# A change to a kernel

A Trainium2 kernel in raw Bass. Each change is traced through the code before it is run; then its result is given, and at the end why.

## The inputs

From the reference program:

~~~python
kernel_name = 'mk_conv_attn_hybrid_d4_conv_nhwc128_c0e06e'
~~~

The reference program's inputs, by name, type and shape:

~~~text
x: float32 [4, 64, 64, 128]
L0_conv_w_qkv: float32 [128, 384]
L0_conv_b_qkv: float32 [384]
L0_conv_w_dw: float32 [384, 1, 3, 3]
L0_conv_b_dw: float32 [384]
L0_conv_pconv_off_w: float32 [4, 32, 32, 3, 3]
L0_conv_w_off: float32 [4, 18, 128]
L0_conv_b_off: float32 [4, 18]
L0_conv_pconv_mask_w: float32 [32, 32, 3, 3]
L0_conv_w_mask: float32 [9, 128]
L0_conv_b_mask: float32 [9]
L0_conv_w_proj: float32 [128, 128]
L0_conv_b_proj: float32 [128]
L1_conv_w_qkv: float32 [128, 384]
L1_conv_w_out: float32 [128, 128]
L1_conv_b_out: float32 [128]
L1_conv_ln_scale: float32 [128]
L2_attn_Wq: float32 [128, 128]
L2_attn_bq: float32 [128]
L2_attn_Wk: float32 [128, 128]
L2_attn_bk: float32 [128]
L2_attn_Wv: float32 [128, 128]
L2_attn_bv: float32 [128]
L2_ffn_gate_w: float32 [64, 128]
L2_ffn_gate_b: float32 [64]
L2_ffn_weight1: float32 [64, 129, 512]
L2_ffn_weight2: float32 [64, 513, 128]
L3_attn_W: float32 [384, 128]
L3_attn_b: float32 [384]
L3_ffn_sigma: float32 [16]
L3_ffn_phi: float32 [4096, 16]
L3_ffn_M_u: float32 [4, 3, 128, 128]
L3_ffn_M_phi_plus: float32 [4, 16, 128, 128]
L3_ffn_M_phi_minus: float32 [4, 16, 128, 128]
L3_ffn_log_weights: float32 [4]
L3_ffn_gumbel: float32 [4]
~~~

## The kernel

This version passes the check below. Parts that the changes do not touch are left out, as marked.

~~~python
from contextlib import ExitStack
import numpy as np
import concourse.bass as bass
from concourse import mybir
F32 = mybir.dt.float32
F32R = mybir.dt.float32r
U32 = mybir.dt.uint32
I32 = mybir.dt.int32
ALU = mybir.AluOpType
ACT = mybir.ActivationFunctionType
AX = mybir.AxisListType.X
P = 128
BATCH, H, W, C = 4, 64, 64, 128
N = H * W
NT = N // P
GROUPS, HC, TAPS = 4, 32, 9
GT = GROUPS * TAPS
CORNERS = 4
TH = H + 1
REC = CORNERS * 2 * HC
PH = H + 2
NG = N // 512
OFFS = 2 * GT + TAPS
QUERY = GT + GT * CORNERS
META = QUERY + C
SIZES = 4
FILTERS, LAGS = 16, 3
CH = 64
FREQ = 64
def bcast(row, n):
    return row.unsqueeze(0).broadcast_to([n, row.shape[0]])
class Stage:
# ... lines 33 to 45 left out
    def sb(self, name, shape, dt=F32):
        return self.ctx.enter_context(self.nc.sbuf_tensor(f"{self.name}_{name}", shape, dt))
    def psum(self, name, shape):
        return self.ctx.enter_context(self.nc.psum_tensor(f"{self.name}_{name}", shape, F32))
    def sem(self, name):
        self.sems.append(self.nc.alloc_semaphore(f"{self.name}_{name}"))
        return self.sems[-1]
class Chain:
    def __init__(self, eng, sem, gate, base=0):
        self.eng, self.sem, self.gate, self.base, self.n = eng, sem, gate, base, 0
# ... lines 56 to 102 left out
def first_layers(nc, A, x, x_chan, records, meta, mid, out):
    AHEAD = 4
# ... lines 105 to 108 left out
    with ExitStack() as ctx:
        st = Stage(nc, ctx, "l01")
# ... lines 111 to 116 left out
        a_chan = area[:, R1:R1 + N]
        k_img, q_img = area[:, R1:R1 + N], area[:, R2:R2 + N]
        pads = [area[:, R3 + i * PH * PH:R3 + (i + 1) * PH * PH].rearrange("p (a b) -> p a b", b=PH) for i in range(3)]
# ... lines 120 to 131 left out
        wq_s = st.sb("wq", [P, 3 * C])
# ... lines 133 to 190 left out
        a_chan0 = rec[:, 2:4, :, :].rearrange("p r k d -> p (r k d)")[:, N:2 * N]
# ... lines 192 to 203 left out
        s_first = st.sem("first")
        s_edge0 = st.sem("edge0")
        s_edge1 = st.sem("edge1")
        a_x = st.sem("a_x")
        a_job = st.sem("a_job")
        a_act = st.sem("a_act")
# ... lines 210 to 217 left out
        a_dw = st.sem("a_dw")
        a_shift = st.sem("a_shift")
        a_form = st.sem("a_form")
        a_eff = st.sem("a_eff")
        a_blk = st.sem("a_blk")
        a_diag = st.sem("a_diag")
        a_qtop = st.sem("a_qtop")
        a_point = st.sem("a_point")
        a_sig = st.sem("a_sig")
        a_meta = st.sem("a_meta")
        a_qst = st.sem("a_qst")
        a_mst = st.sem("a_mst")
        a_rec = st.sem("a_rec")
        a_dve = st.sem("a_dve")
        s_row = [st.sem(f"row{i}") for i in range(AHEAD)]
# ... lines 233 to 271 left out
        TOP, BOTTOM = (0, H // 2), (H // 2, H)
# ... lines 273 to 300 left out
        def acted(b):
            return b * PA + (VF if b else 0)
# ... lines 303 to 308 left out
        def after(jobs, kind, at=NG - 1):
# ... lines 310 to 315 left out
        FIRST = {kind: min(n for n, j in enumerate(lj) if j[0] == kind) for kind, _, _ in lj}
# ... lines 317 to 329 left out
        block = ctx.enter_context(nc.Block())
        SHIFTS = ((0, 0, H), (1, 0, H), (2, 0, H))
        Y = H // 2 - 1
        SHIFTS_TOP = ((0, 0, Y), (1, 0, Y), (2, 0, Y))
        SHIFTS_ACT, SHIFTS_SP = ((0, Y, H), (2, Y, H - Y // 2)), ((1, Y, H), (2, H - Y // 2, H))
        def shift(eng, pieces):
            image = q_img[0:HC, :].rearrange("p (a b) -> p a b", b=W)
            for j, y0, y1 in pieces:
                lost = max(0, j - 1)
                eng.dma_start(pads[0][HC * j:HC * j + HC, 1 + y0:1 + y1, 1 - j + lost:1 - j + W], image[:, y0:y1, lost:W]).then_inc(a_shift, 16)
        def window(f, g, t):
            return pads[f][:, 8 * g + t // 3:8 * g + t // 3 + 8, t % 3:t % 3 + W]
        @block.sync
# ... lines 343 to 359 stand in the diff
                    if b == 2 and slot in (1, 2, 3):
                        keep(1, slot)
                    if slot == 17:
                        if b == 0:
                            for i, rows in enumerate((TOP, BOTTOM)):
# ... lines 365 to 367 left out
                        sp.wait_ge(a_dw, b * 3 + 1)
                        shift(sp, SHIFTS if b else SHIFTS_SP)
# ... lines 370 to 375 stand in the diff
                        sp.dma_start(meta[b:b + 1, t0:NT, :, 0:GT].rearrange("o t p m -> (o p) t m"), index[:, t0:NT, :]).then_inc(a_mst, 16)
                        sp.dma_start(meta[b:b + 1, t0:NT, :, GT:QUERY].rearrange("o t p m -> (o p) t m"), weight[:, t0:NT, :]).then_inc(a_mst, 16)
# ... lines 378 to 381 left out
            def keep(b, part, rows=(0, H)):
                half, dy = part // 2, part % 2
                kept = kv_t if b else kv_t0
                y0, y1 = rows
                for g in range(GROUPS):
                    x0 = 1 + HC * half
                    dst = cells_of(b)[g, 1 - dy + y0:1 - dy + y1, x0:x0 + HC, dy, :].rearrange("y x d -> x y d")
                    src = kept[HC * g:HC * g + HC, 2 * y0 + half:2 * y1:2, :, :].rearrange("p y a d -> p y (a d)")
                    sp.dma_start(dst, src).then_inc(a_rec, 16)
            def linear(b):
                for slot in range(LG):
                    if slot == 0:
                        for i in range(2):
                            sp.wait_ge(s_done[i], 16 * (NT // 2) * (b + 1))
                        if b + 2 < BATCH:
                            sp.wait_ge(a_act, acted(b + 3))
# ... lines 398 to 402 left out
                        sp.dma_start(w_s, A["l1_w_qkv"].rearrange("c (f d) -> c f d", d=C)).then_inc(l_x, 16)
                        sp.dma_start(wo_s, A["l1_w_out"]).then_inc(l_x, 16)
                        sp.dma_start(ls_s, bcast(A["l1_ln_scale"], P)).then_inc(l_x, 16)
                        sp.dma_start(bl_s, A["l1_b_out"].broadcast_to([P, C])).then_inc(l_x, 16)
# ... lines 407 to 413 left out
            first = points(0)
            next(first)
            for dst, src in ((gm_s, A["gmean"]), (bq_s, A["l0_b_qkv"]), (bd_s, A["l0_b_dw"])):
                sp.dma_start(dst[:, :], src).then_inc(s_first, 16)
            sp.dma_start(wd_s[:, :, :], A["l0_w_dw"].rearrange("(f p) k -> p f k", p=P)).then_inc(s_first, 16)
            for dst, src in ((id_s, A["ident"]), (cx_s, A["cx"]), (base_s, A["base"]), (cy_s, A["cy"]), (ct_s, A["ctile"])):
                sp.dma_start(dst[:, :], src).then_inc(s_const, 16)
            sp.dma_start(bo_s[:, 0:2 * GT], bcast(A["l0_b_off"], P)).then_inc(s_const, 16)
# ... lines 422 to 497 left out
        def _(pe):
            pe.wait_ge(s_first, FIRSTS)
            def points(b):
                done_act, done_offs, pj = acted(b), b * NG, plan(b)
                for slot in range(PG):
# ... lines 503 to 510 left out
                    if slot == 3:
                        pe.wait_ge(a_x, loaded(b))
# ... lines 513 to 519 left out
                    for n, (kind, at, own) in enumerate(pj):
# ... lines 521 to 523 left out
                        if n >= NB:
                            if pj[n - NB][0] == "offs":
                                pe.wait_ge(a_offs, done_offs + n - NB + 1 - taken(pj, n - NB + 1))
                            else:
                                pe.wait_ge(a_act, done_act + taken(pj, n - NB + 1))
                        elif b in (1, 2):
                            pe.wait_ge(a_offs, done_offs)
                        if kind == "qkv":
# ... lines 532 to 534 left out
                            last = pe.matmul(bank[:, :], wn_s[:, f * P:f * P + P], (a_chan if b else a_chan0)[:, g * 512:g * 512 + 512], start=True, stop=True)
                        if kind == "vf":
                            if at == 0:
                                pe.wait_ge(a_diag, TAPS)
                            pe.wait_ge(a_act, NG + at + 2)
                            for t in range(TAPS):
                                last = pe.matmul(bank[:, :], taps[t], window(2, at, t), start=t == 0, stop=t == TAPS - 1)
                        if kind == "qt":
                            if at == 0 and b == 0:
                                pe.wait_ge(a_qtop, 1)
                            if at == int(b == 0):
                                pe.wait_ge(a_dw, b * 3 + 1)
                            for t in range(4):
                                i = 4 * at + t
                                last = pe.transpose(bank[:, t * P:t * P + P], q_img[:, i * P:i * P + P], id_s[:, :])
                        if kind == "offc":
                            if at == 0 and b == 0:
                                pe.wait_ge(a_shift, 48)
                                pe.wait_ge(a_eff, 1)
                            if at == int(b == 0):
                                pe.wait_ge(a_shift, b * 48 + 112)
                            o = bank[0:OFFS, :]
                            for dy in range(3):
                                pe.matmul(o, we_s[:, dy, :], pads[0][0:3 * HC, 8 * at + dy:8 * at + dy + 8, 0:W], start=dy == 0, stop=False)
                            last = pe.matmul(o, wc_s[:, :], q_img[:, at * 512:at * 512 + 512], start=False, stop=True)
                        if kind == "offs":
                            pe.wait_ge(a_act, done_act + taken(pj, after(pj, "offc", at)))
# ... lines 562 to 643 left out
        @block.scalar
        def _(act):
            def points(b):
                pj = plan(b)
                for slot in range(PG):
                    if slot == 4:
                        act.wait_ge(a_var, b + 1)
                        act.activation(sc[:, 2:3], sc[:, 4:5], ACT.Sqrt).then_inc(a_std, 1)
                    if slot == 8 and b == 0:
                        act.wait_ge(a_form, 1)
                        act.activation(we_s[:, :, :].rearrange("p d k -> p (d k)"), effect, ACT.Copy).then_inc(a_eff, 1)
                    if slot == 15 and b == 0:
                        act.wait_ge(a_qtop, 1)
                        shift(act, SHIFTS_TOP)
                    if slot == 18 and b == 0:
                        act.wait_ge(a_point, 1)
                        act.activation(off[:, 0:AHEAD, 2 * GT:OFFS], off[:, 0:AHEAD, 2 * GT:OFFS], ACT.Sigmoid).then_inc(a_sig, 1)
                        act.wait_ge(a_dw, 1)
                        shift(act, SHIFTS_ACT)
                    if slot == 36:
                        t0 = 0 if b else AHEAD
                        act.wait_ge(a_point, signed(b, NT))
                        act.activation(off[:, t0:NT, 2 * GT:OFFS], off[:, t0:NT, 2 * GT:OFFS], ACT.Sigmoid).then_inc(a_sig, 1)
                    for n, (kind, at, own) in enumerate(pj):
# ... lines 668 to 671 left out
                        if kind == "qkv":
# ... lines 673 to 675 left out
                            ins = act.activation(pads[f][:, 1 + 8 * g:9 + 8 * g, 1:1 + W], bank[:, :].rearrange("p (a b) -> p a b", b=W),
                                                 ACT.Identity, bias=bn_s[:, f:f + 1])
                        if kind == "qt":
                            if at == 0 and b == 0:
                                for t in range(AHEAD):
                                    act.activation(row[t][:, QUERY:META], bank[:, t * P:t * P + P], ACT.Copy, scale=-float(HC) ** -0.5)
# ... lines 682 to 691 left out
                        ins.then_inc(a_act, 1)
# ... lines 693 to 762 left out
        def _(dve):
            dve.wait_ge(s_first, FIRSTS)
            step_a = Chain(dve, a_dve, s_gate[2])
# ... lines 766 to 786 left out
            def filtered_whole(f, dst, rows=(0, H), t0=0, t1=TAPS):
                y0, y1 = rows
                to = dst.rearrange("p (a b) -> p a b", b=W)[:, y0:y1, :]
                for t in range(t0, t1):
                    win = pads[f][:, t // 3 + y0:t // 3 + y1, t % 3:t % 3 + W]
                    if t == 0:
                        step_a(dve.tensor_scalar(to, win, wd_s[:, f, 0:1], bd_s[:, f:f + 1], ALU.mult, ALU.add))
                    else:
                        step_a(dve.scalar_tensor_tensor(to, win, wd_s[:, f, t:t + 1], to, ALU.mult, ALU.add))
            def filtered(f, g, dst):
                acc = ps_c[:, :].rearrange("p (a b) -> p a b", b=W)
                to = dst[:, g * 512:g * 512 + 512].rearrange("p (a b) -> p a b", b=W)
# ... lines 799 to 801 left out
            def points(b):
# ... lines 803 to 811 left out
                def margin(y0, y1):
                    return dve.memset(pads[0][2 * HC:3 * HC, 1 + y0:1 + y1, W - 1], 0.0)
# ... lines 814 to 827 left out
                def located(part, t0, t1, work, rows, weights):
                    n, at = t1 - t0, slice(t0, t1)
                    py, px, level, above, y0, x0 = work
                    lower, upper = level, above
                    wgt = weights.rearrange("p t (k c) -> p t k c", c=CORNERS)
# ... lines 833 to 855 left out
                for slot in range(PG):
# ... lines 857 to 860 left out
                    if slot == 4:
                        scaling(step_a, a_std, a_nm, b)
                        dve.tensor_scalar(wn_s[:, :], wq_s[:, :], sc[:, 2:3], None, ALU.mult).then_inc(a_norm, 1)
                        for pad in pads:
                            dve.memset(pad[:, 0, :], 0.0)
                            dve.memset(pad[:, PH - 1, :], 0.0)
                            dve.memset(pad[:, 1:1 + H, 0], 0.0)
                            ins = dve.memset(pad[:, 1:1 + H, PH - 1], 0.0)
                        step_a(ins)
# ... lines 870 to 872 left out
                    if slot == 7 and b == 0:
                        dve.wait_ge(a_act, NG)
                        filtered_whole(1, k_img)
                        blocks_of(1)
                        dve.wait_ge(a_act, taken(pj, after(pj, "vf", NG // 2 - 1)))
                        blocks_of(2, TOP)
                        filtered_whole(2, v_img0, (VF * 8, H))
                        dve.wait_ge(a_act, taken(pj, after(pj, "qkv", (0, NG - 1))))
                        filtered_whole(0, q_img, TOP, 0, 7)
                        dve.wait_ge(a_act, taken(pj, after(pj, "vf", VF - 1)))
# ... lines 883 to 889 stand in the diff
                        for part in range(5):
                            located(part, 0, AHEAD, early[0:6], early[6], early_w)
                        dve.wait_ge(a_act, taken(pj, after(pj, "qt", 0)))
                        for t in range(AHEAD):
# ... lines 894 to 902 stand in the diff
                            if f == 0:
                                dve.wait_ge(a_act, acted(b) + min(NG, g + 2))
                            elif g == 0:
                                dve.wait_ge(a_act, acted(b) + (3 * NG if f == 1 else PA))
# ... lines 907 to 924 left out
                    if slot == 38:
                        dve.sem_inc(a_meta, 1)
                    yield
            def linear(b):
# ... lines 929 to 932 left out
                for slot in range(LG):
# ... lines 934 to 937 left out
                    if slot == 9:
# ... lines 939 to 941 left out
                        dve.tensor_copy(nmean, sc[:, 3:4].broadcast_to([P, P])).then_inc(l_nm, 1)
# ... lines 943 to 1016 left out
            first = points(0)
# ... lines 1018 to 1020 left out
            for t in range(TILES):
# ... lines 1022 to 1027 left out
                wgt = row[s][:, GT:QUERY]
# ... lines 1029 to 1066 left out
def gate_layer(nc, x, wq_t, wk, wv, bq, bk, bv, gate_t, gate_b, ident, toks, picks, pooled):
    with ExitStack() as ctx:
        st = Stage(nc, ctx, "l2a")
# ... lines 1070 to 1075 left out
        wq_s = st.sb("wq", [P, C])
# ... lines 1077 to 1095 left out
        shift = [st.sb(f"shift{i}", [P, NT]) for i in range(2)]
# ... lines 1097 to 1110 left out
        s_one = st.sem("one")
# ... lines 1112 to 1136 left out
        ROUND = {key: i + 1 for i, key in enumerate((("one", 0), ("one", 1), ("two", 0), ("one", 2), ("two", 1), ("one", 3), ("two", 2), ("two", 3)))}
        OWN = {("one", 0): 14, ("two", 2): 14, ("two", 3): 14}
        block = ctx.enter_context(nc.Block())
# ... lines 1140 to 1142 left out
        def _(sp):
            for dst, src in ((id_s, ident), (wq_s, wq_t), (wk_s, wk), (wv_s, wv), (gw_s, gate_t)):
                sp.dma_start(dst[:, :], src).then_inc(s_const, 16)
            for i, src in enumerate((bq, bk, bv)):
                sp.dma_start(b3_s[:, i:i + 1], src).then_inc(s_const, 16)
            for h in range(2):
                sp.dma_start(gb_s[EXPERTS * h:EXPERTS * h + EXPERTS, :], gate_b).then_inc(s_const, 16)
            for b in range(BATCH):
                for r in (slice(0, P // 2), slice(P // 2, P)):
                    sp.dma_start(toks[r, b, :, :], tiles(x, b)[r, :, :]).then_inc(s_x[b], 16)
            sp.wait_ge(s_pooled, BATCH)
# ... lines 1154 to 1343 left out
def expert_layer(nc, toks, pick, pooled, w1, b1, w2, b2, ident, out):
    with ExitStack() as ctx:
        st = Stage(nc, ctx, "l2b")
# ... lines 1347 to 1376 left out
        s_add = st.sem("add")
        s_out = st.sem("out")
        JOBS = NT // 2
        block = ctx.enter_context(nc.Block())
# ... lines 1381 to 1383 left out
        def _(sp):
            sp.dma_start(id_s[:, :], ident).then_inc(s_const, 16)
            sp.dma_start(b1_s[:, :], b1).then_inc(s_const, 16)
            sp.dma_start(b2_s[:, :], b2).then_inc(s_const, 16)
            for q in range(QUADS):
                r = q % RING
                if q >= RING:
                    sp.wait_ge(s_h, q - RING + 1)
                sp.dma_start(w1_s[r][:, :, :], w1[4 * q:4 * q + 4, 0:C, :].rearrange("e d h -> d e h")).then_inc(s_w1[r], 16)
                if q >= RING:
                    sp.wait_ge(s_o, q - RING + 1)
                sp.dma_start(w2_s[r][:, :, :, :].rearrange("p e k o -> p e (k o)"),
                             w2[4 * q:4 * q + 4, 0:HIDDEN, :].rearrange("e (p k) o -> p e (k o)", k=HCH)).then_inc(s_w2[r], 16)
            for b in range(BATCH):
                if b % 2 == 0:
                    sp.wait_ge(s_oc, QUADS)
                    sp.wait_ge(s_zero, 1)
                for j in range(4):
                    r = EXPERTS * (b % 2) + j
                    sp.dma_start(res[r:r + EXPERTS - 3:4, b, :], res_q[32 * j + b:32 * j + b + 1, :, :]).then_inc(s_res, 16)
            for pair in range(BATCH // 2):
                for part in range(4):
                    sp.wait_ge(s_add, pair * JOBS + (part + 1) * JOBS // 4)
                    t = slice(part * NT // 4, part * NT // 4 + NT // 4)
                    for h in range(2):
                        sp.dma_start(tiles(out, 2 * pair + h)[:, t, :], toks[:, 2 * pair + h, t, :]).then_inc(s_out, 16)
            sp.wait_ge(s_out, 16 * 4 * BATCH)
# ... lines 1411 to 1464 left out
        def _(act):
            for q in range(QUADS):
                act.wait_ge(s_h, q + 1)
                if q >= 2:
                    act.wait_ge(s_t, q - 1)
                act.activation(act_h[q % 2][:, :, :].rearrange("p k m -> p m k"), ps_h[q % 2][:, :].rearrange("p (m k) -> p m k", k=HCH),
                               ACT.Gelu).then_inc(s_gelu, 1)
        @block.gpsimd
        def _(pool):
            pool.memset(res[:, :, :], 0.0).then_inc(s_zero, 1)
        @block.vector
        def _(dve):
            dve.memset(pool_s[:, :, :], 0.0).then_inc(s_pad, 1)
            dve.wait_ge(s_pad, 1)
            dve.tensor_copy(pool_s[:, :, 0:BATCH], pooled[:, :, :].rearrange("p b e -> p e b")).then_inc(s_pad, 1)
            dve.wait_ge(s_const, 48)
            dve.tensor_copy(sel[:, :, :], id_s[0:EXPERTS, 0:EXPERTS].unsqueeze(2).broadcast_to([EXPERTS, EXPERTS, 32])).then_inc(s_pad, 1)
            def copy(q):
                dve.wait_ge(s_t, q + 1)
                if q >= 2:
                    dve.wait_ge(s_o, q - 1)
                dve.tensor_copy(act_t[q % 2][:, :, :].rearrange("p k m -> p (k m)"), ps_t[q % 2][:, :]).then_inc(s_tc, 1)
            def keep(q):
                dve.wait_ge(s_o, q + 1)
                dve.tensor_copy(res_q[:, q, :], ps_o[q % 2][:, :]).then_inc(s_oc, 1)
            for q in range(QUADS + 1):
                if q < QUADS:
                    copy(q)
                if q >= 1:
                    keep(q - 1)
            for pair in range(BATCH // 2):
                for g in range(JOBS):
                    n = pair * JOBS + g
# ... lines 1498 to 1516 stand in the diff
        s_in = st.sem("in")
        s_mat = [st.sem(f"mat{i}") for i in range(SIZES)]
# ... lines 1519 to 1524 left out
        block = ctx.enter_context(nc.Block())
        @block.sync
        def _(sp):
            for dst, src in ((z, bcast(log_weights, P)), (gu, bcast(gumbel, P)), (sg, bcast(sigma, P)), (cin, chunk_in)):
                sp.dma_start(dst[:, :], src).then_inc(s_in, 16)
# ... lines 1530 to 1537 stand in the diff
            act.wait_ge(s_z, 1)
            act.activation(soft[:, :], z[:, :], ACT.Exp, bias=peak[:, :], accum_out=total[:, :]).then_inc(s_exp, 1)
            for _ in range(2):
                act.activation(sg[:, :], sg[:, :], ACT.Sqrt).then_inc(s_root, 1)
                act.wait_ge(s_root, _ + 1)
        @block.vector
        def _(dve):
# ... lines 1545 to 1549 left out
            dve.sem_inc(s_z, 1)
# ... lines 1551 to 1556 left out
            for i in range(SIZES):
                step(dve.tensor_tensor(hard[:, i:i + 1], hard[:, i:i + 1], none[:, :], ALU.mult))
                step(dve.tensor_tensor(none[:, :], none[:, :], hard[:, i:i + 1], ALU.subtract))
            step(dve.tensor_tensor(wgt[:, :], hard[:, :], soft[:, :], ALU.subtract))
            step(dve.tensor_tensor(wgt[:, :], wgt[:, :], soft[:, :], ALU.add))
            step(dve.tensor_scalar(tile_mask[:, :], tin[:, 0, :], hard[:, 0:1], None, ALU.mult))
            step(dve.tensor_scalar(chunk_mask[:, :], cin[:, 0:1], hard[:, 0:1], None, ALU.mult))
            for i in range(1, SIZES):
# ... lines 1565 to 1581 stand in the diff
        toks = [st.sb(f"tok{i}", [P, NT, C]) for i in range(2)]
        chans = [st.sb(f"chan{i}", [P, 2 + N]) for i in range(2)]
        q_c = st.sb("q_c", [P, N])
# ... lines 1585 to 1593 left out
        xin = [st.sb(f"xin{i}", [P, PIECE]) for i in range(2)]
        xout = [st.sb(f"xout{i}", [P, PIECE]) for i in range(3)]
        fresh = k_t
# ... lines 1597 to 1602 stand in the diff
        bqk = st.sb("bqk", [P, 2])
        bv_s = st.sb("bv", [P, C])
        den = st.sb("den", [P, NT])
        lst = st.sb("lst", [P, NT, 6])
        lmv = st.sb("lmv", [P, NT, 2])
        lve = st.sb("lve", [P, NT])
        lrt = st.sb("lrt", [P, NT])
        lsc = st.sb("lsc", [P, NT])
# ... lines 1611 to 1616 stand in the diff
        s_v = st.sem("v")
        s_var = st.sem("var")
        s_std = st.sem("std")
        s_one = st.sem("one")
# ... lines 1621 to 1653 left out
        ROUND = {("one", 0): 1}
# ... lines 1655 to 1658 left out
        block = ctx.enter_context(nc.Block())
# ... lines 1660 to 1664 left out
        def _(sp):
            for dst, src in ((id_s, ident), (cs_s, causal), (bqk, b_qk)):
                sp.dma_start(dst[:, :], src).then_inc(s_const, 16)
            sp.dma_start(w_s[:, :, :], w_t.rearrange("c (f d) -> c f d", d=C)).then_inc(s_const, 16)
            sp.dma_start(bv_s[:, :], b_v.broadcast_to([P, C])).then_inc(s_const, 16)
# ... lines 1670 to 1672 left out
            def pieces(b, two):
                image = normal[b, :, :].rearrange("(c s) d -> c (s d)", s=CH)
                for i in two:
                    n = 1 + 4 * b + i
                    if n >= 2:
                        sp.wait_ge(s_job, AT["f", (n - 3) // 4, (n - 3) % 4 * 4 + 3] + 1 if n > 2 else AT["phi", 0, 1] + 1)
                    for h in range(2):
                        at = HALF * h + PIECE * i
                        sp.dma_start(xin[n % 2][CH * h:CH * h + CH, :], image[:, at:at + PIECE]).then_inc(s_in[n % 2], 16)
            load(0)
            load(1)
            for h in range(2):
                sp.dma_start(dx[CH * h:CH * h + CH, :], dft_x).then_inc(s_in[0], 16)
            sp.dma_start(xin[0][0:CH, :], phi).then_inc(s_in[0], 16)
            for b in range(BATCH):
                sp.wait_ge(s_two, b + 1)
                for r in HALVES:
                    sp.dma_start(tiles(normal, b)[r, :, :], unit[r, :, :]).then_inc(s_unitout, 16)
                sp.wait_ge(s_unitout, b * 32 + 32)
                pieces(b, (0, 1))
                sp.wait_ge(s_res, b + 1)
                for r in HALVES:
                    sp.dma_start(tiles(resid, b)[r, :, :], toks[b % 2][r, :, :]).then_inc(s_out, 16)
                if b + 2 < BATCH:
                    sp.wait_ge(s_out, b * 32 + 32)
                    load(b + 2)
# ... lines 1699 to 1704 stand in the diff
            pe.wait_ge(s_zero, 3)
            for n, (kind, b, g, _) in enumerate(jobs):
# ... lines 1707 to 1710 left out
                if g == 0:
                    if kind == "u":
                        pe.wait_ge(s_one, b + 1)
# ... lines 1714 to 1830 left out
        def _(dve):
# ... lines 1832 to 1844 left out
            def low(kind, b):
                src = q_c if kind == "q" else k_c
# ... lines 1847 to 1849 left out
            def joined(kind, b):
                src = q_c if kind == "q" else k_c
# ... lines 1852 to 1915 left out
def spectral_products(nc, x_hat, phi_hat, mats, ident, dft_phi, dft_in, dft_out, lag_in, y_raw, y_hat):
    with ExitStack() as ctx:
        st = Stage(nc, ctx, "l3p")
# ... lines 1919 to 1927 left out
        to = [st.sb(f"to{i}", [P, P]) for i in range(2)]
# ... lines 1929 to 1939 left out
        s_mat = st.sem("mat")
# ... lines 1941 to 1965 left out
        block = ctx.enter_context(nc.Block())
# ... lines 1967 to 2036 left out
        def _(pool):
            gate = s_gate[1]
            pool.memset(own[:, :, :, :], 0.0).then_inc(s_zero, 1)
            pool.wait_ge(s_mat, 2)
            pool.memset(xs[1], 0.0).then_inc(s_zero, 1)
            pool.wait_ge(s_const, CONSTS)
            pool.wait_ge(s_zero, 2)
            def body(t):
                if t.has(2):
                    if t.has(0):
                        hold(pool, s_psi, t.n + 1, gate)
                    f = four[t.side(2)][:, :, :]
                    pool.tensor_copy(f, fil[:, t.row(2), :].broadcast_to([P, 8, FILTERS])).then_inc(s_four, 1)
                    hold(pool, s_four, 2 * t.n + 5, gate)
                    pool.tensor_tensor(f, f, lag[:, :, :], ALU.mult).then_inc(s_four, 1)
            turns(pool, body)
# ... lines 2053 to 2184 left out
        def _(dve):
            gate = s_gate[4]
            dve.tensor_tensor(joint[:, 0:FILTERS, :], mats[:, 0, :, :], mats[:, 1, :, :], ALU.add).then_inc(s_mat, 1)
            dve.tensor_tensor(joint[:, FILTERS:2 * FILTERS, :], mats[:, 0, :, :], mats[:, 1, :, :], ALU.subtract).then_inc(s_mat, 1)
            for j in range(1, 8, 2):
                dve.wait_ge(s_turn, j + 1)
                dve.tensor_copy(ms[:, 4 * j:4 * j + 4, :].rearrange("p i d -> p (i d)"), ps[j // 2 % 3][:, 1, :]).then_inc(s_msd, 1)
            def keep(t, q):
                hold(dve, s_fill, SETS * t.n + q + 1, gate)
                for h in range(2):
                    x = 8 * q + 4 * h + 2
                    dve.tensor_copy(mix[t.side(0)][:, x:x + 2, :, :].rearrange("p x c e -> p (x c e)"),
                                    ps[(2 * q + h) % 3][:, 1, :]).then_inc(s_setd, 1)
            def image(t, half):
                hold(dve, s_xt, 2 * t.n + half + 1, gate)
                dve.tensor_copy(xs[t.side(0)][:, :, :, 4 * half:4 * half + 4].rearrange("p a m (b r) -> p b a m r", b=2),
                                ps_m[:, :].rearrange("p (b a m r) -> p b a m r", b=2, a=2, r=2)).then_inc(s_xc, 1)
            def body(t):
                if t.has(1):
                    hold(dve, s_psi, t.n + 2, gate)
                    dve.tensor_copy(psi[t.side(1)][:, :], ps_m[:, 0:P]).then_inc(s_psic, 1)
                if t.has(0):
                    for q in range(SETS):
                        keep(t, q)
                        if q in (3, 5):
                            image(t, q // 2 - 1)
            turns(dve, body)
def spectral_return(nc, y_hat, dft_y, chunk_mask, resid, out):
    with ExitStack() as ctx:
        st = Stage(nc, ctx, "l3r")
        PIECES = 4
# ... lines 2216 to 2226 left out
        s_add = st.sem("add")
        s_out = [st.sem(f"out{i}") for i in range(RING)]
        block = ctx.enter_context(nc.Block())
        def at(n):
            piece = n % PIECES
# ... lines 2232 to 2235 left out
        def _(sp):
            sp.dma_start(dy[:, :], dft_y).then_inc(s_const, 16)
            for n in range(JOBS):
                pair, cols = at(n)
                r = n % RING
                if n >= RING:
                    sp.wait_ge(s_out[r], 16)
                for h in range(2):
                    image = y_hat[2 * pair + h:2 * pair + h + 1, :, :, :, :].rearrange("b a w s d -> (b a w) (s d)")
                    sp.dma_start(yin[r][h][:, :], image[:, cols]).then_inc(s_in[r], 16)
                sp.dma_start(tok[r][:, :], chunks(resid, pair)[:, cols]).then_inc(s_in[r], 16)
        @block.tensor
        def _(pe):
            pe.wait_ge(s_const, 16)
            for n in range(JOBS):
                r = n % RING
                pe.wait_ge(s_in[r], 48 * (n // RING + 1))
                for g in range(NX):
                    m = n * NX + g
                    if m >= 8:
                        pe.wait_ge(s_add, m - 7)
                    for h in range(2):
                        mm = pe.matmul(ps[m % 8][CH * h:CH * h + CH, :], dy[:, :], yin[r][h][:, g * 512:g * 512 + 512], start=True, stop=True)
                    mm.then_inc(s_job, 1)
        @block.vector
        def _(dve):
            for m in range(JOBS * NX):
                dve.wait_ge(s_job, m + 1)
                t = tok[m // NX % RING][:, m % NX * 512:m % NX * 512 + 512]
                dve.scalar_tensor_tensor(t, ps[m % 8][:, :], chunk_mask[:, :], t, ALU.mult, ALU.add).then_inc(s_add, 1)
        @block.scalar
        def _(act):
            for n in range(JOBS):
                pair, cols = at(n)
                act.wait_ge(s_add, (n + 1) * NX)
                act.dma_start(chunks(out, pair)[:, cols], tok[n % RING][:, :]).then_inc(s_out[n % RING], 16)
            for r in range(RING):
                act.wait_ge(s_out[r], 16 * (1 + int(r + RING < JOBS)))
def host_constants():
    p = np.arange(P)
    ident = np.eye(P, dtype=np.float32)
# ... lines 2277 to 2279 left out
    by = ((k // 3 - 1)[None, :] * dil[:, None]).reshape(-1)
# ... lines 2281 to 2294 left out
    dft_x = np.concatenate([item0(cos, one), item0(-sin, alt)], 1)[:CH]
# ... lines 2296 to 2303 left out
    first, last = slice(0, CH // 2), slice(CH // 2, CH)
# ... lines 2305 to 2318 left out
    causal = p[:, None] <= p[None, :]
    tile_in = np.broadcast_to(np.arange(NT)[None, :] < (NT >> np.arange(SIZES))[:, None], (P, SIZES, NT))
    chunk_in = p[:, None] % CH < (CH >> np.arange(SIZES))[None, :]
# ... lines 2322 to 2324 left out
def l0_arrays(i):
    a = {n: np.asarray(i["L0_conv_" + n]) for n in ("w_qkv", "b_qkv", "w_dw", "b_dw", "pconv_off_w", "w_off", "b_off", "pconv_mask_w", "w_mask", "b_mask", "w_proj", "b_proj")}
    x_chan = np.asarray(i["x"]).reshape(BATCH, N, C).transpose(0, 2, 1)
    return dict(
        x_chan=x_chan, l0_w_qkv=a["w_qkv"], l0_b_qkv=a["b_qkv"].reshape(3, P).T, l0_w_dw=a["w_dw"].reshape(3 * C, TAPS), l0_b_dw=a["b_dw"].reshape(3, P).T,
# ... lines 2330 to 2348 left out
def layer2(nc, x, out, A):
    with ExitStack() as ctx:
        st = Stage(nc, ctx, "l2")
# ... lines 2352 to 2354 left out
        gate_layer(nc, x, A["l2_wq_t"], A["l2_wk"], A["l2_wv"], A["l2_bq"], A["l2_bk"], A["l2_bv"], A["l2_gate_t"], A["l2_gate_b"],
                   A["ident"], toks, picks, pooled)
        expert_layer(nc, toks, picks, pooled, A["l2_w1"], A["l2_b1"], A["l2_w2"], A["l2_b2"], A["ident"], out)
def l3_arrays(i):
    a = {n: np.asarray(i["L3_" + n]) for n in ("attn_W", "attn_b", "ffn_sigma", "ffn_phi", "ffn_M_u", "ffn_M_phi_plus", "ffn_M_phi_minus",
                                               "ffn_log_weights", "ffn_gumbel")}
    return dict(
        l3_w_t=a["attn_W"].T, l3_b_qk=a["attn_b"][:2 * C].reshape(2, C).T, l3_b_v=a["attn_b"][2 * C:].reshape(1, C),
        l3_sigma=a["ffn_sigma"], l3_phi=a["ffn_phi"].reshape(CH, CH * FILTERS),
        l3_m_u=a["ffn_M_u"], l3_m_plus=a["ffn_M_phi_plus"], l3_m_minus=a["ffn_M_phi_minus"],
        l3_log_weights=a["ffn_log_weights"], l3_gumbel=a["ffn_gumbel"])
def layer3(nc, x, out, A):
    resid = nc.dram_tensor("l3_resid", (BATCH, N, C), F32).ap()
    normal = nc.dram_tensor("l3_normal", (BATCH, N, C), F32).ap()
    phi_hat = nc.dram_tensor("l3_phi_hat", (2, FREQ, CH, FILTERS), F32).ap()
    x_hat = nc.dram_tensor("l3_x_hat", (BATCH, 2, FREQ, CH, C), F32).ap()
    y_raw = nc.dram_tensor("l3_y_raw", (FREQ, 4, P, C), F32).ap()
    y_hat = nc.dram_tensor("l3_y_hat", (BATCH, 2, FREQ, CH, C), F32).ap()
# ... lines 2373 to 2385 stand in the diff
def build(nc, A, out):
    x1, x2, x3 = (nc.dram_tensor(f"x{i}", (BATCH, N, C), F32).ap() for i in (1, 2, 3))
    layers01(nc, A["x"], x1, x2, A)
    layer2(nc, x2, x3, A)
    layer3(nc, x3, out, A)
def kernel(**inputs):
# ... lines 2392 to 2397 left out
    A = {n: nc.dram_tensor(n, a.shape, mybir.dt.from_np(a.dtype), kind="ExternalInput").ap() for n, a in arrays.items()}
    out = nc.dram_tensor("out", (BATCH, N, C), F32, kind="ExternalOutput").ap()
    build(nc, A, out)
    r = run_bass_kernel_spmd(nc, [arrays], core_ids=[0])
    return r.results[0]["out"].reshape(BATCH, H, W, C)
~~~

## The check

Each version is built for the chip and then run in the instruction-level simulator with its race detector on. The run must end, and the outputs must be finite and agree with the reference within bounds. A version can fail by a data race, a semaphore race, a deadlock, NaN or inf, wrong values, a read of memory that it has not written, or a refusal by the build. The simulator fills memory that was never written with NaN and refuses most reads of bytes that still belong to an earlier tile.

## Change 1, to the kernel above

~~~diff
--- before.py
+++ after.py
@@ -343,17 +343,19 @@
         def _(sp):
             def batch(dram, b):
                 return dram[b:b + 1, :, :].rearrange("o (t p) c -> (o p) t c", p=P)
+            def image_of(b):
+                for r in (slice(0, P // 2), slice(P // 2, P)):
+                    sp.dma_start((a_chan if b else a_chan0)[r, :], x_chan[b, r, :]).then_inc(a_x, 16)
+                sp.dma_start(wq_s[:, :], A["l0_w_qkv"]).then_inc(a_x, 16)
             def points(b):
                 for slot in range(PG):
-                    if slot == 0:
-                        if b in (1, 2):
+                    if slot == 0 and b != 1:
+                        if b == 2:
                             sp.wait_ge(a_act, acted(b))
                             sp.wait_ge(a_blk, turned_in(b - 1))
                         if b >= 3:
                             sp.wait_ge(l_fin, b - 2)
-                        for r in (slice(0, P // 2), slice(P // 2, P)):
-                            sp.dma_start((a_chan if b else a_chan0)[r, :], x_chan[b, r, :]).then_inc(a_x, 16)
-                        sp.dma_start(wq_s[:, :], A["l0_w_qkv"]).then_inc(a_x, 16)
+                        image_of(b)
                         if b == 0:
                             sp.dma_start(wt_s, A["l0_pconv_off"]).then_inc(a_x, 16)
                             sp.dma_start(wt_m, A["l0_pconv_mask"]).then_inc(a_x, 16)
@@ -370,6 +372,10 @@
                     if slot == 24:
                         sp.wait_ge(a_act, acted(b) + taken(plan(b), after(plan(b), "qt")))
                         sp.dma_start(meta[b:b + 1, :, :, QUERY:META].rearrange("o t p m -> (o p) t m"), qry).then_inc(a_qst, 16)
+                    if slot == 38 and b == 0:
+                        sp.wait_ge(a_act, acted(1))
+                        sp.wait_ge(s_row[AHEAD - 1], 16)
+                        image_of(1)
                     if slot == 39:
                         sp.wait_ge(a_meta, b + 1)
                         t0 = 0 if b else AHEAD
@@ -883,7 +889,9 @@
                         blocks_of(2, BOTTOM)
                         filtered_whole(0, q_img, TOP, 7, TAPS)
                         margin(0, Y).then_inc(a_qtop, 1)
-                        filtered_whole(0, q_img, BOTTOM, 0, 4)
+                        filtered_whole(0, q_img, BOTTOM)
+                        step_a(margin(Y, H))
+                        dve.sem_inc(a_dw, 3)
                         dve.wait_ge(s_const, CONSTS)
                         shifts(0)
                         dve.wait_ge(a_offs, 1)
@@ -894,9 +902,6 @@
                             dve.tensor_copy(row[t][:, GT:QUERY], early_w[:, t, :])
                             step_a(dve.tensor_copy(row[t][:, 0:GT].bitcast(U32), early[6].bitcast(U32)[:, t, :]))
                             dve.sem_inc(s_row[t], 16)
-                        filtered_whole(0, q_img, BOTTOM, 4, TAPS)
-                        step_a(margin(Y, H))
-                        dve.sem_inc(a_dw, 3)
                     for f, slots in ((0, range(9, 17)), (1, range(18, 26)), (2, (30, 31, 32, 33, 39, 40, 41, 42))):
                         if b and slot in slots:
                             g = slots.index(slot)
@@ -1498,19 +1503,16 @@
                     dve.wait_ge(s_job, n + 1)
                     sums = toks[:, 2 * pair:2 * pair + 2, 2 * g:2 * g + 2, :]
                     dve.tensor_tensor(sums, sums, ps[n % 4][:, :].rearrange("p (t b c) -> p b t c", t=2, b=2), ALU.add).then_inc(s_add, 1)
-def choose_candidate(nc, log_weights, gumbel, sigma, m_plus, m_minus, m_u, tile_in, chunk_in, mats, mats_u, tile_mask, chunk_mask):
+def choose_candidate(nc, log_weights, gumbel, sigma, m_u, tile_in, chunk_in, wgt, sg, mats_u, tile_mask, chunk_mask):
     with ExitStack() as ctx:
         st = Stage(nc, ctx, "l3c")
         z = st.sb("z", [P, SIZES])
         gu = st.sb("gu", [P, SIZES])
         soft = st.sb("soft", [P, SIZES])
         hard = st.sb("hard", [P, SIZES])
-        wgt = st.sb("wgt", [P, SIZES])
         none = st.sb("none", [P, 1])
         peak = st.sb("peak", [P, 1])
         total = st.sb("total", [P, 1])
-        sg = st.sb("sg", [P, FILTERS])
-        mp = st.sb("mp", [P, 2, SIZES, FILTERS, C])
         mu = st.sb("mu", [P, SIZES, LAGS, C])
         tin = st.sb("tin", [P, SIZES, NT])
         cin = st.sb("cin", [P, SIZES])
@@ -1530,8 +1532,6 @@
             sp.dma_start(tin[:, :, :], tile_in).then_inc(s_in, 16)
             for i in range(SIZES):
                 sp.dma_start(mu[:, i, :, :], m_u[i].rearrange("k d e -> d k e")).then_inc(s_mat[i], 16)
-                for s, m in enumerate((m_plus, m_minus)):
-                    sp.dma_start(mp[:, s, i, :, :], m[i].rearrange("k d e -> d k e")).then_inc(s_mat[i], 16)
             sp.wait_ge(s_end, 1)
         @block.scalar
         def _(act):
@@ -1565,17 +1565,14 @@
                 step(dve.scalar_tensor_tensor(tile_mask[:, :], tin[:, i, :], hard[:, i:i + 1], tile_mask[:, :], ALU.mult, ALU.add))
                 step(dve.scalar_tensor_tensor(chunk_mask[:, :], cin[:, i:i + 1], hard[:, i:i + 1], chunk_mask[:, :], ALU.mult, ALU.add))
             for i in range(SIZES):
-                dve.wait_ge(s_mat[i], 3 * 16)
-                for dst, src in ((mats[:, 0, :, :], mp[:, 0, i, :, :]), (mats[:, 1, :, :], mp[:, 1, i, :, :]), (mats_u[:, :, :], mu[:, i, :, :])):
-                    if i == 0:
-                        step(dve.tensor_scalar(dst, src, wgt[:, 0:1], None, ALU.mult))
-                    else:
-                        step(dve.scalar_tensor_tensor(dst, src, wgt[:, i:i + 1], dst, ALU.mult, ALU.add))
+                dve.wait_ge(s_mat[i], 16)
+                if i == 0:
+                    step(dve.tensor_scalar(mats_u[:, :, :], mu[:, 0, :, :], wgt[:, 0:1], None, ALU.mult))
+                else:
+                    step(dve.scalar_tensor_tensor(mats_u[:, :, :], mu[:, i, :, :], wgt[:, i:i + 1], mats_u[:, :, :], ALU.mult, ALU.add))
             dve.wait_ge(s_root, 2)
-            for s in range(2):
-                step(dve.tensor_tensor(mats[:, s, :, :], mats[:, s, :, :], sg[:, :].unsqueeze(2).broadcast_to([P, FILTERS, C]), ALU.mult))
             dve.sem_inc(s_end, 1)
-def causal_attention_layer(nc, x, w_t, b_qk, b_v, causal, ident, tile_mask, mats_u, resid, normal, phi, dft_x, phi_hat, x_hat):
+def causal_attention_layer(nc, x, w_t, b_qk, b_v, causal, ident, tile_mask, mats_u, m_plus, m_minus, wgt, sg, mats, resid, normal, phi, dft_x, phi_hat, x_hat):
     V1 = C + 1
     with ExitStack() as ctx:
         st = Stage(nc, ctx, "l3a")
@@ -1597,6 +1594,8 @@
         unit = k_c[:, :].rearrange("p (t c) -> p t c", c=C)
         scr = att[:, :, :].rearrange("p t k -> p (t k)")
         part = st.sb("part", [P, 4, C])
+        KS = 2
+        piece = [st.sb(f"piece{i}", [P, KS, C]) for i in range(2)]
         id_s = st.sb("id", [P, P])
         cs_s = st.sb("cs", [P, P])
         w_s = st.sb("w", [P, 3, C])
@@ -1611,6 +1610,9 @@
         ps = [st.psum(f"ps{i}", [P, 512]) for i in range(8)]
         s_const = st.sem("const")
         s_zero = st.sem("zero")
+        s_first = st.sem("first")
+        s_piece = [st.sem(f"piece{i}") for i in range(2)]
+        s_mixed = st.sem("mixed")
         s_x = [st.sem(f"x{i}") for i in range(2)]
         s_job = st.sem("job")
         s_act = st.sem("act")
@@ -1699,6 +1701,35 @@
                 pieces(b, (2, 3))
             sp.wait_ge(s_out, BATCH * 32)
             sp.wait_ge(s_unitout, BATCH * 32)
+        @block.gpsimd
+        def _(pool):
+            PARTS = [(sign, k) for sign in range(2) for k in range(0, FILTERS, KS)]
+            pieces = [(i, sign, k) for i in range(1, SIZES) for sign, k in PARTS]
+            def source(i, sign, k0, k1):
+                return (m_plus, m_minus)[sign][i, k0:k1, :, :].rearrange("k d e -> d k e")
+            def fetch(n):
+                i, sign, k = pieces[n]
+                pool.dma_start(piece[n % 2][:, :, :], source(i, sign, k, k + KS)).then_inc(s_piece[n % 2], 16)
+            pool.wait_ge(s_one, 1)
+            for sign in range(2):
+                pool.dma_start(mats[:, sign, :, :], source(0, sign, 0, FILTERS)).then_inc(s_first, 16)
+            fetch(0)
+            pool.wait_ge(s_first, 32)
+            for sign in range(2):
+                pool.tensor_scalar(mats[:, sign, :, :], mats[:, sign, :, :], wgt[:, 0:1], None, ALU.mult).then_inc(s_mixed, 1)
+            for n, (i, sign, k) in enumerate(pieces):
+                pool.wait_ge(s_mixed, 2 + 2 * n)
+                if n + 1 < len(pieces):
+                    fetch(n + 1)
+                pool.wait_ge(s_piece[n % 2], 16 * (n // 2 + 1))
+                here, to = piece[n % 2][:, :, :], mats[:, sign, k:k + KS, :]
+                pool.tensor_scalar(here, here, wgt[:, i:i + 1], None, ALU.mult).then_inc(s_mixed, 1)
+                pool.wait_ge(s_mixed, 3 + 2 * n)
+                pool.tensor_tensor(to, to, here, ALU.add).then_inc(s_mixed, 1)
+            pool.wait_ge(s_mixed, 2 + 2 * len(pieces))
+            for sign in range(2):
+                pool.tensor_tensor(mats[:, sign, :, :], mats[:, sign, :, :], sg[:, :].unsqueeze(2).broadcast_to([P, FILTERS, C]), ALU.mult).then_inc(s_mixed, 1)
+            pool.wait_ge(s_mixed, 4 + 2 * len(pieces))
         @block.tensor
         def _(pe):
             pe.wait_ge(s_const, 5 * 16)
@@ -2373,13 +2404,15 @@
     with ExitStack() as ctx:
         st = Stage(nc, ctx, "l3")
         mats = st.sb("mats", [P, 2, FILTERS, C])
+        wgt = st.sb("wgt", [P, SIZES])
+        sg = st.sb("sg", [P, FILTERS])
         mats_u = st.sb("mats_u", [P, LAGS, C])
         tile_mask = st.sb("tile_mask", [P, NT])
         chunk_mask = st.sb("chunk_mask", [P, 1])
-        choose_candidate(nc, A["l3_log_weights"], A["l3_gumbel"], A["l3_sigma"], A["l3_m_plus"], A["l3_m_minus"], A["l3_m_u"],
-                         A["tile_in"], A["chunk_in"], mats, mats_u, tile_mask, chunk_mask)
+        choose_candidate(nc, A["l3_log_weights"], A["l3_gumbel"], A["l3_sigma"], A["l3_m_u"],
+                         A["tile_in"], A["chunk_in"], wgt, sg, mats_u, tile_mask, chunk_mask)
         causal_attention_layer(nc, x, A["l3_w_t"], A["l3_b_qk"], A["l3_b_v"], A["causal"], A["ident"], tile_mask,
-                               mats_u, resid, normal, A["l3_phi"], A["dft_x"], phi_hat.rearrange("a w s k -> (a w) (s k)"),
+                               mats_u, A["l3_m_plus"], A["l3_m_minus"], wgt, sg, mats, resid, normal, A["l3_phi"], A["dft_x"], phi_hat.rearrange("a w s k -> (a w) (s k)"),
                                x_hat.rearrange("b a w s d -> b (a w) (s d)"))
         spectral_products(nc, x_hat, phi_hat, mats, A["ident"], A["dft_phi"], A["dft_in"], A["dft_out"], A["lag_in"], y_raw, y_hat)
         spectral_return(nc, y_hat, A["dft_y"], chunk_mask, resid, out)
~~~

### Trace

1. Hunks in order.
 - Layer 0 SP: new `image_of(b)` (`a_chan`/`a_chan0`, `wq_s`, `a_x`). Slot 0 skips b=1 and its `a_blk` wait.
 - SP slot 38, b=0: waits on `a_act` and `s_row[3]`, then `image_of(1)`.
 - DVE slot 7, b=0: taps 4 to 8 of BOTTOM, `margin(Y, H)` and `a_dw` += 3 move before the early locate. The old tail is removed.
 - `choose_candidate`: `mp`, its DMAs and the `mats` sums go; `wgt` and `sg` become arguments; the `s_mat` wait goes 48 to 16.
 - Attention: `piece` buffers, semaphores `s_first`, `s_piece`, `s_mixed`, and a gpsimd body computing `mats`.
 - `layer3`: allocates `wgt`, `sg` and passes them.

2. `a_x` counts. Before, b=1 issued two image halves and `wq_s`, 48 in all. `image_of(1)` issues the same three. b=0 still issues its extra loads at slot 0, and b=2 and b=3 keep theirs. The sequence of increments is unchanged, so `loaded(b)` keeps its meaning.

3. Does the early image overwrite live data? `a_chan` for b=1 is `area[:, R1:R1+N]`, the same bytes as `k_img`. The printed writers and readers of `k_img` in b=0 are `filtered_whole(1, k_img)` and `blocks_of(1)`, both on DVE at the head of slot 7. The dropped `a_blk` wait covered the block reads. `sp.wait_ge(s_row[AHEAD - 1], 16)` is satisfied by `dve.sem_inc(s_row[t], 16)` at t=3, which follows those reads, the chained filters on q and the copies in `row[3]`. The FIFO plus the chained `step_a` ops put the k reads long before it. PE reads of batch 0's image use `a_chan0`, another buffer. `acted(1)` = PA + VF covers every batch-0 ACT evacuation, hence the matmuls before them.

4. The old load also came after SP's `a_meta` wait in slot 39; the new one comes before it. Does the remaining locate work of batch 0 sit in `k_img`? The buffers for `work` and the calls in slots 8 to 38 are in left-out lines, so this stays undecided. From batch 1 on, `k_img` carries filter output from slot 18, so a work area shared by all batches would not naturally live there. The early work area is covered by the `s_row[3]` wait in any case. No printed line shows a conflict.

5. `wq_s` is read by DVE at slot 4 for `wn_s`, before slot 7 in the same queue, with `a_norm` raised on that op. PE's qkv matmuls read `wn_s`. The overwrite at slot 38 trails both.

6. Is the `s_row[3]` wait ambiguous? The first 16 comes only from DVE; a refill of row 3 can come only after tile 3 has been consumed. The value only grows, and the first increment is the one required. For a deadlock, SP would have to owe batch 0 something after slot 38: its next items are meta stores, while ACT's last batch-0 jobs depend on shifts issued at slot 17. Nothing points back.

7. Filter move. `filtered_whole(0, q_img, BOTTOM)` runs t=0..8: the t=0 op initializes, eight more accumulate. TOP also reaches 9 through `0, 7` and `7, TAPS`. BOTTOM reads pad rows 32 to 65. Concurrent `SHIFTS_TOP` writes rows 1 to 31 (Y=31), disjoint. `margin(Y, H)` clears rows 32 to 64 of column 63, partitions 64 to 95. It follows all BOTTOM taps, and partitions 64 to 95 of row 32, also read by TOP, are done too. `a_dw` = 3 then releases SHIFTS_ACT and SHIFTS_SP, as before but earlier. DVE needs `a_offs` 1 afterwards, which depends on the 48 of the top shift, released by `a_qtop` already. ACT slot 18 waits on `a_point` and then `a_dw`; both are met by DVE without a cycle.

8. `choose_candidate`: one `mu` DMA per `s_mat[i]` gives 16, the new wait. `wgt` is final before the masks; `sg` gets two Sqrt passes, and DVE waits for `s_root` 2 before `s_end`, which SP awaits. Both tensors now belong to the enclosing `l3` stage, so they outlive this one and are written before the attention block.

9. gpsimd loop. PARTS has 2 signs × 8 k values = 16; pieces = 3 × 16 = 48. Two initial DMAs bring `s_first` to 32; two scalings bring `s_mixed` to 2.
 - n=0: wait 2, fetch(1) into piece[1], wait `s_piece[0]` 16, scale to 3, wait 3, add to 4.
 - n=1: wait 4, fetch(2) into piece[0], whose reader finished at 4; wait `s_piece[1]` 16.
 - n=24: wait 50, `s_piece[0]` at 16·13 = 208, the thirteenth even fetch. Each parity has only one fetch outstanding, so partial DMA counts cannot mix.
 - n=47: wait 96, no fetch, `s_piece[1]` 16·24 = 384, add reaches 98.
 The final wait 98 precedes the `sg` products; 100 = 4 + 96 ends it. The Trainium skill (GPSIMD Engine Reference) warns that consecutive Pool instructions do not synchronize the cores; every dependent pair here has a semaphore wait, and the unsynchronized pairs touch different signs.

10. Values and legality. Candidate 0 is scaled by `wgt[:, 0:1]`, the others by `wgt[:, i:i + 1]`, then everything by `sg`: the old sum. All operands are in SBUF. The DMA source `k d e -> d k e` gives [128, 2, 128], matching `piece`, with contiguous 512-byte rows. `s_one` 1 already gates PE's "u" job for b=0, so it will arrive.

11. Space: attention gains 2 × 2 × 128 × 4 = 2048 bytes for `piece`, plus 80 for `wgt` and `sg`; the choice stage loses 65536 bytes of `mp`. The attention total cannot be formed from the printed lines. Whether that block already had a gpsimd body lies in left-out lines as well.

12. Weighing: the counters close and the filter move keeps its order. The riskiest new access is the batch-1 image written over `k_img` at slot 38; `sp.wait_ge(s_row[AHEAD - 1], 16)` closes its printed readers, leaving unprinted scratch use as the remaining doubt. The forecast is a pass.

Verdict before the run: it passes the check (chance of passing: 77 in 100).

### Result

The version failed with a semaphore race.

~~~text
SemaphoreRace: PE (I-3274) waits for semaphore $117 l01_a_shift >= 48, which can be met by Activation (I-5633) (incremented it to 16), Activation (I-5634) (incremented it to 32), Activation (I-5635) (incremented it to 48) and also by Activation (I-5635) (incremented it to 48), SP (I-117) (incremented it to 64), SP (I-118) (incremented it to 80): on hardware the wait may pass after either.
~~~

## Trying a fix

The message says that PE's `pe.wait_ge(a_shift, 48)` counts Activation's three top shifts (16, 32, 48), while SP's two shifts (64, 80) may increment the same semaphore without being ordered after that wait. The change raised `a_dw` by 3 before `dve.wait_ge(a_offs, 1)`. SP's slot 17 waits only for `a_dw` >= 1, as far as printed, before `shift(sp, SHIFTS_SP)`, so its DMAs can complete beside the top ones. Before, the raise came after the `a_offs` wait: the first "offs" job follows "offc" 0, whose PE wait is the named one, so both bottom shift groups came later. Step 7 called this merely "as before but earlier". A repair can restore that order. Raising `a_dw` just after the `a_offs` wait does so without changing any count, keeps the filters early and still precedes `located`. A separate semaphore would change totals that left-out waits likely use.

~~~diff
--- before.py
+++ after.py
@@ -892,8 +892,8 @@
                         filtered_whole(0, q_img, BOTTOM)
                         step_a(margin(Y, H))
-                        dve.sem_inc(a_dw, 3)
                         dve.wait_ge(s_const, CONSTS)
                         shifts(0)
                         dve.wait_ge(a_offs, 1)
+                        dve.sem_inc(a_dw, 3)
                         for part in range(5):
                             located(part, 0, AHEAD, early[0:6], early[6], early_w)
~~~

PE's wait for 48 now precedes the first `a_offs`, DVE's `a_dw` and so every bottom shift; the increments 64 to 112 are ordered after it. No deadlock is expected, since the kernel before the change also waited for `a_offs` before raising `a_dw`, and no total changes. What remains is a fault the first message may have hidden, chiefly the early image over `k_img` if left-out locate scratch lies there, or the new Pool loop. A pass is likelier than not. Chance of passing: 77 in 100.

The patched version passed the check.

The run confirms that raising `a_dw` after `dve.wait_ge(a_offs, 1)` clears the race; the patched version was not run on a chip. The fault is cured with more order than needed: the bottom shifts and PE's later "qt" jobs wait for an offset job again. "SP's slot 17 waits only for" rests partly on lines 365 to 367, left out. The lines that raise `a_offs` are left out as well, so that its first count follows PE's wait is inferred from the "offs" job's printed wait and borne out by the run. The left-out totals are a guess; a semaphore for the top pieces would do, with the totals of the later waits on `a_shift` lowered to match.

## Why change 1 failed

By the rule for a wait for at least a count, an uncounted increment is safe when it is ordered after the wait or after the counted increments. Before the change, the raise's place behind DVE's `a_offs` wait gave the first of these orders.

A chip could be harmed: the Trainium skill (DMA: Bandwidth & Descriptors) states that DMAs in flight sharing one semaphore can fill each other's count. PE could then read `pads[0]` before the top shift has landed.

The trace in hindsight. Step 7 went wrong. After noting the earlier release, it tested only overlapping rows and a possible cycle. It assumed that `a_shift` counts stay meaningful when the release moves, though the same step mentions "the 48 of the top shift".

The printed code was enough to raise the doubt. `shift` ends every piece with `.then_inc(a_shift, 16)` on either engine. Listing the incrementers of `a_shift` against PE's wait shows, for batch 0, the three intended pieces from ACT, two bottom pieces from ACT and two from SP. ACT's bottom pieces also stand behind `act.wait_ge(a_point, 1)`, and the message does not name them; no printed order puts SP's after the wait or after the three counted increments. Lines 365 to 367 are left out, and the message confirms that nothing in them orders SP's two.

Step 12's "the counters close and the filter move keeps its order" therefore does not hold for `a_shift`. The doubt it ranked highest, the batch-1 image over `k_img`, is not what the check reported, and the patched version keeps that load and passes. The recount of `s_mixed` and `s_piece` in step 9 holds.

To carry over. When a release such as `a_dw` moves earlier past a wait, list every DMA it frees and each semaphore those DMAs increment, and check that no wait for a smaller count on that semaphore had been protected only by the old position.
